# A change to a kernel

A Trainium2 kernel in Tile for eight cores. Each change is traced through the code before it is run; then its result is given, and at the end why.

## The inputs

From the reference program:

~~~python
kernel_name = 'mk_flamingo_gated_d1_seqx_r4_a6f72b'
~~~

The reference program's inputs, by name, type and shape, before any split over the cores:

~~~text
x: bfloat16 [4, 512, 512]
ctx_512: bfloat16 [4, 512, 128]
g_xattn: bfloat16 [1]
g_ffn: bfloat16 [1]
L0_xattn_W_k: bfloat16 [128, 128]
L0_xattn_b_k: bfloat16 [128]
L0_xattn_ln_gamma: bfloat16 [512]
L0_xattn_ln_beta: bfloat16 [512]
L0_ffn_gate_weight: bfloat16 [8, 512]
L0_ffn_w_gate: bfloat16 [8, 352, 512]
L0_ffn_w_up: bfloat16 [8, 352, 512]
L0_ffn_w_down: bfloat16 [8, 512, 352]
L0_ffn_sw_gate: bfloat16 [704, 512]
L0_ffn_sw_up: bfloat16 [704, 512]
L0_ffn_sw_down: bfloat16 [512, 704]
~~~

## The kernel

This version passes the check below.

~~~python
from concourse import bass, mybir
from concourse.libnrt import (
    PhysicalAddress,
    get_dma_mask_from_physical,
    logical_to_physical_core_id,
)
F32 = mybir.dt.float32
BF = mybir.dt.bfloat16
I32 = mybir.dt.int32
ALU = mybir.AluOpType
ACTF = mybir.ActivationFunctionType
AX = mybir.AxisListType
C8 = ("core_a", "core_b", "hbm")
E, CAP = 8, 128
FT = (128, 128, 96)
S512 = 512 ** -0.5
def input_shard_spec():
    return {
        "x": (("core_a", "core_b"), "hbm", None),
        "ctx_512": (("core_a", "core_b"), None, None),
        "L0_ffn_w_gate": (C8, None, None),
        "L0_ffn_w_up": (C8, None, None),
        "L0_ffn_w_down": (C8, None, None),
        "L0_ffn_sw_gate": ("hbm", ("core_a", "core_b")),
        "L0_ffn_sw_up": ("hbm", ("core_a", "core_b")),
        "L0_ffn_sw_down": (("core_a", "core_b"), "hbm"),
    }
def kernel(tc, ins, outs):
    nc = tc.nc
    V, S, G, PE, SP = nc.vector, nc.scalar, nc.gpsimd, nc.tensor, nc.sync
    out = outs[0]
    groups = [list(range(8))]
    with tc.sbuf_pool(name="sb", bufs=1) as sb, tc.sbuf_pool(name="wk", bufs=2) as wk, \
            tc.psum_pool(name="pt", bufs=2) as ptr, tc.psum_pool(name="pm", bufs=1) as pmm:
        def tile(shape, dt, name):
            return sb.tile(shape, dt, name=name)
        mm = [pmm.tile([128, 512], F32, name=f"mm{i}") for i in range(4)]
        acc = [pmm.tile([128, 512], F32, name=f"acc{i}") for i in range(2)]
        turn = [0]
        def bank():
            turn[0] += 1
            return mm[turn[0] % 4]
        def tp():
            return ptr.tile([128, 1024], BF, name="tp", tag="tp")
        x_sb = tile([128, 2, 512], BF, "x_sb")
        ctx_sb = tile([128, 4, 128], BF, "ctx_sb")
        w_sb = tile([128, 128], BF, "w_sb")
        gam = tile([128, 512], BF, "gam")
        bet = tile([128, 512], BF, "bet")
        gx = tile([128, 2], BF, "gx")
        gw_sb = tile([8, 512], BF, "gw_sb")
        sg_sb = tile([88, 4, 128], BF, "sg_sb")
        su_sb = tile([88, 4, 128], BF, "su_sb")
        sd_sb = tile([128, 352], BF, "sd_sb")
        wg_sb = tile([128, 3, 512], BF, "wg_sb")
        wu_sb = tile([128, 3, 512], BF, "wu_sb")
        wd_sb = tile([128, 4, 352], BF, "wd_sb")
        SP.dma_start(out=x_sb[:], in_=ins["x"][0].rearrange("(i p) h -> p i h", p=128))
        S.dma_start(out=ctx_sb[:], in_=ins["ctx_512"][0].rearrange("(j p) c -> p j c", p=128))
        SP.dma_start(out=sg_sb[:], in_=ins["L0_ffn_sw_gate"].rearrange("(m p) h -> p m h", p=88))
        SP.dma_start(out=su_sb[:], in_=ins["L0_ffn_sw_up"].rearrange("(m p) h -> p m h", p=88))
        ident = tile([128, 128], BF, "ident")
        V.memset(ident[:], 0.0)
        G.affine_select(out=ident[:], in_=ident[:], compare_op=ALU.not_equal, fill=1.0, base=0,
                        pattern=[[-1, 128]], channel_multiplier=1)
        G.dma_start(out=w_sb[:], in_=ins["L0_xattn_W_k"][:, :])
        onesm = tile([128, 128], BF, "onesm")
        V.memset(onesm[:], 1.0 / 512)
        ones1 = tile([128, 128], BF, "ones1")
        V.memset(ones1[:], 1.0)
        nhalf = tile([128, 1], F32, "nhalf")
        V.memset(nhalf[:], -0.5)
        ebase = tile([128, 16], F32, "ebase")
        V.memset(ebase[:], 2.718281828459045)
        warm = tile([128, 1], F32, "warm")
        S.activation(warm[:], nhalf[:], ACTF.Exp)
        for t in mm:
            V.memset(t[:], 0.0)
        G.dma_start(out=gx[:, 0:1], in_=ins["g_xattn"][:].unsqueeze(0).to_broadcast([128, 1]))
        G.dma_start(out=gx[:, 1:2], in_=ins["g_ffn"][:].unsqueeze(0).to_broadcast([128, 1]))
        G.dma_start(out=gam[:], in_=ins["L0_xattn_ln_gamma"][:].unsqueeze(0).to_broadcast([128, 512]))
        G.dma_start(out=bet[:], in_=ins["L0_xattn_ln_beta"][:].unsqueeze(0).to_broadcast([128, 512]))
        G.dma_start(out=gw_sb[:], in_=ins["L0_ffn_gate_weight"][:, :])
        for m in range(3):
            for dst, nm in ((wg_sb, "L0_ffn_w_gate"), (wu_sb, "L0_ffn_w_up")):
                SP.dma_start(out=dst[0:FT[m], m, :], in_=ins[nm][0, 128 * m:128 * m + FT[m], :])
            if m == 0:
                SP.dma_start(out=sd_sb[:], in_=ins["L0_ffn_sw_down"][:, :])
        SP.dma_start(out=wd_sb[:], in_=ins["L0_ffn_w_down"][0].rearrange("(c p) f -> p c f", p=128))
        mS = tile([128, 2, 352], BF, "mS")
        mSD = tile([128, 3, 128], BF, "mSD")
        mG = [tile([128, 4, 2, fm], BF, f"mG{m}") for m, fm in enumerate(FT)]
        mD = [tile([128, 3, 128], BF, f"mD{h}") for h in range(4)]
        aS = tile([128, 8, 2, 352], BF, "aS")
        aSD = tile([128, 8, 3, 128], BF, "aSD")
        aGt = [tile([128, 64 * fm + 128 - fm], BF, f"aG{m}") for m, fm in enumerate(FT)]
        aG = [t[:, 0:64 * fm].rearrange("p (r f) -> p r f", r=8) for t, fm in zip(aGt, FT)]
        V.memset(aGt[2][:, 64 * 96:], 0.0)
        aD = [tile([128, 8, 3, 128], BF, f"aD{h}") for h in range(4)]
        o_sb = tile([128, 2, 2, 256], BF, "o_sb")
        o_all = tile([128, 2, 8, 2, 256], BF, "o_all")
        def flat(ap):
            n = len(ap.shape) - 1
            names = " ".join("abcd"[:n])
            return ap.rearrange(f"p {names} -> p ({names})") if n > 1 else ap
        def flat8(ap):
            n = len(ap.shape) - 2
            names = " ".join("abcd"[:n])
            return ap.rearrange(f"p r {names} -> p r ({names})") if n > 1 else ap
        V.memset(mSD[96:128, 2, :], 0.0)
        for h in range(4):
            V.memset(mD[h][96:128, 2, :], 0.0)
        utri = tile([128, 128], BF, "utri")
        G.affine_select(out=utri[:], in_=ones1[:], compare_op=ALU.is_gt, fill=0.0, base=0,
                        pattern=[[1, 128]], channel_multiplier=-1)
        iota = tile([128, 512], F32, "iota")
        G.iota(iota[:], pattern=[[1, 512]], base=0, channel_multiplier=0, allow_small_or_imprecise_dtypes=True)
        iotab = tile([128, CAP], BF, "iotab")
        G.tensor_copy(iotab[:], iota[:, 0:CAP])
        pieces = [(mS, flat8(aS[:])), (mSD, flat8(aSD[:]))] + [(mG[m], aG[m]) for m in range(3)] + \
            [(mD[h], flat8(aD[h][:])) for h in range(4)]
        with tc.collective(replica_groups=groups, shared_outs=[a for _, a in pieces] + [o_all[:]],
                           sems=len(pieces) + 2) as cc:
            tg = tile([128, 2], F32, "tg")
            S.activation(tg[:], gx[:], ACTF.Tanh)
            tgx, tgf = tg[:, 0:1], tg[:, 1:2]
            xT = tile([128, 4, 256], BF, "xT")
            p = tp()
            for j in range(4):
                for i in range(2):
                    PE.transpose(p[:, j * 256 + i * 128:j * 256 + i * 128 + 128],
                                 x_sb[:, i, j * 128:(j + 1) * 128], ident[:])
            V.tensor_copy(xT[:, 0:2, :].rearrange("p a b -> p (a b)"), p[:, 0:512])
            S.copy(xT[:, 2:4, :].rearrange("p a b -> p (a b)"), p[:, 512:1024])
            p_mean = bank()
            for j in range(4):
                PE.matmul(p_mean[:, 0:128], onesm[:], ctx_sb[:, j, :], start=(j == 0), stop=(j == 3))
            for j in range(4):
                PE.matmul(p_mean[:, 128:129], ctx_sb[:, j, :], onesm[:, 0:1], start=(j == 0), stop=(j == 3))
            p_c = tp()
            for j in range(4):
                PE.transpose(p_c[:, j * 128:(j + 1) * 128], ctx_sb[:, j, :], ident[:])
            cmean = tile([128, 129], F32, "cmean")
            V.tensor_copy(cmean[:], p_mean[:, 0:129])
            ctxc = tile([128, 4, 128], BF, "ctxc")
            V.tensor_tensor(ctxc[:], ctx_sb[:], cmean[:, 0:128].unsqueeze(1).to_broadcast([128, 4, 128]), ALU.subtract)
            p_a = bank()
            PE.matmul(p_a[:, 0:128], w_sb[:], w_sb[:], start=True, stop=True)
            a_sb = tile([128, 128], BF, "a_sb")
            S.copy(a_sb[:], p_a[:, 0:128])
            ctxcT = tile([128, 512], BF, "ctxcT")
            V.tensor_scalar(ctxcT[:], p_c[:, 0:512], cmean[:, 128:129], None, ALU.subtract)
            p_u = bank()
            for j in range(4):
                PE.matmul(p_u[:, 0:256], ctxc[:, j, :], xT[:, j, :], start=(j == 0), stop=(j == 3))
            uT = tile([128, 256], BF, "uT")
            S.copy(uT[:], p_u[:, 0:256])
            p_ac = bank()
            PE.matmul(p_ac[:], a_sb[:], ctxcT[:], start=True, stop=True)
            acT = tile([128, 512], BF, "acT")
            V.tensor_copy(acT[:], p_ac[:])
            epsb, m2, nb = [], [], []
            for i in range(2):
                st = wk.tile([128, 6], F32, name="st")
                mv = wk.tile([128, 2], F32, name="mv")
                V.bn_stats(st[:], x_sb[:, i, :])
                V.bn_aggr(mv[:], st[:])
                eb = tile([128, 1], F32, f"epsb{i}")
                V.tensor_scalar(eb[:], mv[:, 1:2], 1e-5, 512e-6, ALU.add, ALU.mult)
                epsb.append(eb)
                a = tile([128, 1], F32, f"m2{i}")
                V.scalar_tensor_tensor(a[:], tgx, 1.0 / 512, mv[:, 0:1], ALU.mult, ALU.add)
                b = tile([128, 1], F32, f"nb{i}")
                V.tensor_scalar(b[:], a[:], -S512, None, ALU.mult)
                m2.append(a)
                nb.append(b)
            x2 = tile([128, 2, 512], F32, "x2")
            xhi = tile([128, 2, 512], BF, "xhi")
            xlo = tile([128, 2, 512], BF, "xlo")
            xhT = tile([128, 4, 256], BF, "xhT")
            xlT = tile([128, 4, 256], BF, "xlT")
            lows = []
            for i in range(2):
                p_s = bank()
                PE.matmul(p_s[:], uT[:, i * 128:(i + 1) * 128], acT[:], start=True, stop=True)
                junk = wk.tile([128, 512], BF, name="junk")
                ssq = wk.tile([128, 1], F32, name="ssq")
                S.activation(junk[:], p_s[:], ACTF.Square, scale=S512, accum_out=ssq[:])
                v = wk.tile([128, 1], F32, name="v")
                V.tensor_scalar(v[:], ssq[:], epsb[i][:], None, ALU.add)
                r = wk.tile([128, 1], F32, name="r")
                G.tensor_tensor(r[:], v[:], nhalf[:], ALU.pow)
                zt = wk.tile([128, 512], F32, name="zt")
                V.scalar_tensor_tensor(zt[:], p_s[:], r[:], gam[:], ALU.mult, ALU.mult)
                mx = wk.tile([128, 1], F32, name="mx")
                V.tensor_tensor_reduce(zt[:], zt[:], bet[:], 1.0, -3.0e38, ALU.add, ALU.max, mx[:])
                nmx = wk.tile([128, 1], F32, name="nmx")
                V.tensor_scalar_mul(nmx[:], mx[:], -1.0)
                ex = wk.tile([128, 512], F32, name="ex")
                sm = wk.tile([128, 1], F32, name="sm")
                S.activation(ex[:], zt[:], ACTF.Exp, bias=nmx[:], accum_out=sm[:])
                rs = wk.tile([128, 1], F32, name="rs")
                V.reciprocal(rs[:], sm[:])
                V.tensor_mul(rs[:], rs[:], tgx)
                V.scalar_tensor_tensor(x2[:, i, :], ex[:], rs[:], x_sb[:, i, :], ALU.mult, ALU.add)
                junk2 = wk.tile([128, 512], BF, name="junk")
                var = wk.tile([128, 1], F32, name="var")
                S.activation(junk2[:], x2[:, i, :], ACTF.Square, scale=S512, bias=nb[i][:], accum_out=var[:])
                v2 = wk.tile([128, 1], F32, name="v2")
                V.tensor_scalar_add(v2[:], var[:], 1e-5)
                r2 = wk.tile([128, 1], F32, name="r2")
                G.tensor_tensor(r2[:], v2[:], nhalf[:], ALU.pow)
                V.tensor_scalar(xhi[:, i, :], x2[:, i, :], m2[i][:], r2[:], ALU.subtract, ALU.mult)
                lows.append(r2)
                p = tp()
                for k in range(4):
                    PE.transpose(p[:, k * 128:(k + 1) * 128], xhi[:, i, k * 128:(k + 1) * 128], ident[:])
                V.tensor_copy(xhT[:, :, i * 128:(i + 1) * 128], p[:, 0:512].rearrange("p (k t) -> p k t", k=4))
            flip = [0]
            def evac(dst, src):
                flip[0] ^= 1
                if flip[0]:
                    V.tensor_copy(dst, src)
                else:
                    S.copy(dst, src)
            def gather(n):
                m_, a_ = pieces[n]
                inc = cc.remote_dma_broadcast_einops(a_, flat(m_[:]), remote_sem=cc.sems[n],
                                                     repeat="R p f -> S p R f")
                cc.wait_inc(cc.sems[n], inc, acquire=[a_])
            p = tp()
            for q, t in enumerate((sg_sb, su_sb)):
                for m in range(4):
                    o = q * 352 + m * 88
                    PE.transpose(p[:, o:o + 88], t[:, m, :], ident[0:88, 0:88])
            evac(flat(mS[:]), p[:, 0:704])
            gather(0)
            p = tp()
            for m, fm in enumerate(FT):
                PE.transpose(p[0:fm, m * 128:(m + 1) * 128], sd_sb[:, 128 * m:128 * m + fm], ident[:])
            evac(mSD[:, 0:2, :].rearrange("p a b -> p (a b)"), p[:, 0:256])
            evac(mSD[0:96, 2, :], p[0:96, 256:384])
            gather(1)
            for m, fm in enumerate(FT):
                p = tp()
                for k in range(4):
                    for q, t in enumerate((wg_sb, wu_sb)):
                        o = (k * 2 + q) * fm
                        PE.transpose(p[:, o:o + fm], t[0:fm, m, k * 128:(k + 1) * 128], ident[0:fm, 0:fm])
                evac(flat(mG[m][:]), p[:, 0:8 * fm])
                gather(2 + m)
            for h in range(4):
                p = tp()
                for m, fm in enumerate(FT):
                    PE.transpose(p[0:fm, m * 128:(m + 1) * 128], wd_sb[:, h, 128 * m:128 * m + fm], ident[:])
                evac(mD[h][:, 0:2, :].rearrange("p a b -> p (a b)"), p[:, 0:256])
                evac(mD[h][0:96, 2, :], p[0:96, 256:384])
                gather(5 + h)
            for i in range(2):
                nm = wk.tile([128, 1], F32, name="nm")
                V.scalar_tensor_tensor(nm[:], m2[i][:], -1.0, lows[i][:], ALU.mult, ALU.mult)
                xf = wk.tile([128, 512], F32, name="ex")
                S.activation(xf[:], x2[:, i, :], ACTF.Identity, scale=lows[i][:], bias=nm[:])
                G.tensor_tensor(xlo[:, i, :], xf[:], xhi[:, i, :], ALU.subtract)
                p = tp()
                for k in range(4):
                    PE.transpose(p[:, k * 128:(k + 1) * 128], xlo[:, i, k * 128:(k + 1) * 128], ident[:])
                S.copy(xlT[:, :, i * 128:(i + 1) * 128], p[:, 0:512].rearrange("p (k t) -> p k t", k=4))
            gwT = tile([128, 4, 8], BF, "gwT")
            p = tp()
            for k in range(4):
                PE.transpose(p[:, k * 8:(k + 1) * 8], gw_sb[:, k * 128:(k + 1) * 128], ident[0:8, 0:8])
            V.tensor_copy(flat(gwT[:]), p[:, 0:32])
            iota8 = iota[:, 0:8].unsqueeze(1).to_broadcast([128, 2, 8])
            p_l = bank()
            for i in range(2):
                for n, src in enumerate((xhT, xlT)):
                    for k in range(4):
                        PE.matmul(p_l[:, i * 8:i * 8 + 8], src[:, k, i * 128:(i + 1) * 128], gwT[:, k, :],
                                  start=(n == 0 and k == 0), stop=(n == 1 and k == 3))
            lg = tile([128, 2, 8], F32, "lg")
            V.tensor_copy(flat(lg[:]), p_l[:, 0:16])
            m8 = tile([128, 2, 8], F32, "m8")
            i8 = tile([128, 2, 8], mybir.dt.uint32, "i8")
            for i in range(2):
                V.max_with_indices(out_max=m8[:, i, :], out_indices=i8[:, i, :], in_=lg[:, i, :])
            i8f = tile([128, 2, 8], F32, "i8f")
            V.tensor_copy(i8f[:], i8[:])
            es = tile([128, 2, 2, 8], F32, "es")
            ls = tile([128, 2, 2, 8], F32, "ls")
            for s in range(2):
                V.tensor_tensor(es[:, s], iota8, i8f[:, :, s:s + 1].to_broadcast([128, 2, 8]), ALU.is_equal)
                V.tensor_tensor(ls[:, s], iota8, i8f[:, :, s:s + 1].to_broadcast([128, 2, 8]), ALU.is_gt)
            mx2 = tile([128, 2, 2, 8], BF, "mx2")
            V.tensor_tensor(mx2[:, :, 0, :], es[:, 0], es[:, 1], ALU.add)
            V.tensor_tensor(mx2[:, :, 1, :], ls[:, 0], ls[:, 1], ALU.add)
            dd = tile([128, 2, 8], F32, "dd")
            V.tensor_tensor(dd[:], m8[:], m8[:, :, 0:1].to_broadcast([128, 2, 8]), ALU.subtract)
            el = tile([128, 2, 8], F32, "el")
            G.tensor_tensor(flat(el[:]), ebase[:], flat(dd[:]), ALU.pow)
            p_pos = bank()
            PE.matmul(p_pos[:, 0:8], utri[:], mx2[:, 0, 0, :], start=True, stop=True)
            PE.matmul(p_pos[:, 8:16], ones1[:], mx2[:, 0, 0, :], start=True, stop=False)
            PE.matmul(p_pos[:, 8:16], utri[:], mx2[:, 1, 0, :], start=False, stop=True)
            for i in range(2):
                PE.matmul(p_pos[:, 16:32], ones1[:], mx2[:, i].rearrange("p a b -> p (a b)"),
                          start=(i == 0), stop=(i == 1))
            tab = tile([1, 16], I32, "tab")
            V.tensor_scalar(tab[:, 0:8], p_pos[0:1, 16:24], 1.0, float(CAP), ALU.max, ALU.min)
            V.tensor_copy(tab[:, 8:16], p_pos[0:1, 24:32])
            pos = tile([128, 32], F32, "pos")
            V.tensor_copy(pos[:], p_pos[:, 0:32])
            pv = pos[:, 0:16].rearrange("p (i e) -> p i e", i=2)
            pm1 = tile([128, 2, 8], F32, "pm1")
            V.scalar_tensor_tensor(pm1[:], pv, 1.0, mx2[:, :, 0, :], ALU.add, ALU.mult)
            pmb = tile([128, 2, 8], BF, "pmb")
            V.tensor_scalar_add(pmb[:], pm1[:], -1.0)
            P = tile([128, 2, 8, CAP], BF, "P")
            for i in range(2):
                V.tensor_tensor(P[:, i], iotab[:].unsqueeze(1).to_broadcast([128, 8, CAP]),
                                pmb[:, i, :].unsqueeze(2).to_broadcast([128, 8, CAP]), ALU.is_equal)
            why = "the table is clamped to this range where it is written"
            _, cnts = nc.values_load_multi_w_load_instructions(
                tab[0:1, 0:8], engines=[mybir.EngineType.PE], min_val=1, max_val=CAP,
                skip_runtime_bounds_check_because=why)
            srs = [PE.shape_register(e) for e in range(8)]
            for e0, e1 in ((0, 3), (3, 6), (6, 8)):
                PE.move_shape(srs[e0:e1], [[(1, cnts[e])] for e in range(e0, e1)])
            gs = tile([128, 6, 256], BF, "gs")
            def gate(dst, pg, pu, rows, cols):
                sl = wk.tile([128, 512], BF, name="sl")
                S.activation(sl[0:rows, 0:cols], pg, ACTF.Silu)
                V.tensor_tensor(dst, sl[0:rows, 0:cols], pu, ALU.mult)
            for ft, n in enumerate(FT):
                pg, pu = bank(), bank()
                for half in range(2):
                    for q, dst in enumerate((pg, pu)):
                        for k in range(4):
                            PE.matmul(dst[0:n, half * 256:(half + 1) * 256],
                                      aS[:, 2 * k + half, q, ft * 128:ft * 128 + n], xhT[:, k, :],
                                      start=(k == 0), stop=(k == 3))
                gate(gs[0:n, 2 * ft:2 * ft + 2, :].rearrange("p a b -> p (a b)"), pg[0:n, :], pu[0:n, :], n, 512)
            aSDv = aSD[:].rearrange("p (c s) t h -> p s t c h", s=2)
            for i in range(2):
                for t in range(6):
                    n = FT[t // 2]
                    PE.matmul(acc[i][:], gs[0:n, t, i * 128:(i + 1) * 128], aSDv[0:n, t % 2, t // 2],
                              start=(t == 0), stop=False, skip_group_check=True)
            xs = tile([128, 4, E * CAP], BF, "xs")
            for hf in range(2):
                for k in range(4):
                    p_d = bank()
                    for ee in range(4):
                        e = 4 * hf + ee
                        for i in range(2):
                            PE.matmul(p_d[:, ee * CAP:(ee + 1) * CAP].shape_from_register(srs[e]),
                                      xhi[:, i, k * 128:(k + 1) * 128],
                                      P[:, i, e, :].shape_from_register(srs[e]),
                                      start=(i == 0), stop=(i == 1), skip_group_check=True)
                    evac(xs[:, k, hf * 512:(hf + 1) * 512], p_d[:])
            gT = tile([128, 3, E * CAP], BF, "gT")
            G.memset(gT[96:128, 2, :], 0.0)
            for m, fm in enumerate(FT):
                for hf in range(2):
                    pg, pu = bank(), bank()
                    for ee in range(4):
                        e = 4 * hf + ee
                        for q, dst in enumerate((pg, pu)):
                            for k in range(4):
                                w0 = ((e * 4 + k) * 2 + q) * fm
                                PE.matmul(dst[:, ee * CAP:(ee + 1) * CAP].shape_from_register(srs[e]),
                                          aGt[m][:, w0:w0 + 128],
                                          xs[:, k, e * CAP:(e + 1) * CAP].shape_from_register(srs[e]),
                                          start=(k == 0), stop=(k == 3), skip_group_check=True)
                    gate(gT[0:fm, m, hf * 512:(hf + 1) * 512], pg[0:fm, :], pu[0:fm, :], fm, 512)
            z8 = tile([128, 2], F32, "z8")
            V.tensor_reduce(z8[:], el[:], AX.X, ALU.add)
            den = tile([128, 2], F32, "den")
            V.scalar_tensor_tensor(den[:], z8[:], 1e-20, el[:, :, 1], ALU.mult, ALU.add)
            V.tensor_scalar_add(den[:], den[:], 1.0)
            wv = tile([128, 2, 2], F32, "wv")
            V.reciprocal(wv[:, 0, :], den[:])
            V.tensor_mul(wv[:, 1, :], wv[:, 0, :], el[:, :, 1])
            t1 = tile([128, 2, 2, 8], F32, "t1")
            lp = tile([128, 2, 2], F32, "lp")
            op = tile([128, 2, 2], F32, "op")
            gp = tile([128, 2, 2], F32, "gp")
            wm = tile([128, 2, 2], F32, "wm")
            for s in range(2):
                V.tensor_tensor(t1[:, s], es[:, s], pv, ALU.mult)
            V.tensor_reduce(lp[:], t1[:], AX.X, ALU.add)
            t2 = tile([128, 2, 2, 8], F32, "t2")
            V.tensor_tensor(t2[:].rearrange("p a b e -> p (a b) e"), es[:].rearrange("p a b e -> p (a b) e"),
                            pos[:, 24:32].unsqueeze(1).to_broadcast([128, 4, 8]), ALU.mult)
            V.tensor_reduce(op[:], t2[:], AX.X, ALU.add)
            V.tensor_add(gp[:], lp[:], op[:])
            V.scalar_tensor_tensor(wm[:], lp[:], float(CAP), wv[:], ALU.is_lt, ALU.mult)
            Wm = tile([128, 2, 512], BF, "Wm")
            for i in range(2):
                wa = wk.tile([128, 512], BF, name="wa")
                wb = wk.tile([128, 512], BF, name="wb")
                V.tensor_scalar(wa[:], iota[:], gp[:, 0, i:i + 1], wm[:, 0, i:i + 1], ALU.is_equal, ALU.mult)
                V.tensor_scalar(wb[:], iota[:], gp[:, 1, i:i + 1], wm[:, 1, i:i + 1], ALU.is_equal, ALU.mult)
                V.tensor_add(Wm[:, i, :], wa[:], wb[:])
            WT = tile([128, 4, 256], BF, "WT")
            p = tp()
            for s in range(4):
                for i in range(2):
                    PE.transpose(p[:, s * 256 + i * 128:s * 256 + (i + 1) * 128], Wm[:, i, s * 128:(s + 1) * 128], ident[:])
            evac(flat(WT[:]), p[:])
            offs = []
            for eng in (mybir.EngineType.DVE, mybir.EngineType.Activation):
                _, o = nc.values_load_multi_w_load_instructions(
                    tab[0:1, 8:16], engines=[eng], min_val=0, max_val=512,
                    skip_runtime_bounds_check_because="prefix sums of at most 512 assignments")
                offs.append(o)
            yT = tile([128, 4, 512 + CAP], BF, "yT")
            G.memset(yT[:], 0.0)
            y = tile([128, 4, 512], BF, "y")
            for h in range(4):
                for hf in range(2):
                    p_y = bank()
                    for ee in range(4):
                        e = 4 * hf + ee
                        for m, fm in enumerate(FT):
                            PE.matmul(p_y[:, ee * CAP:(ee + 1) * CAP].shape_from_register(srs[e]),
                                      aD[h][:, e, m, :],
                                      gT[:, m, e * CAP:(e + 1) * CAP].shape_from_register(srs[e]),
                                      start=(m == 0), stop=(m == 2), skip_group_check=True)
                    for ee in range(4):
                        e = 4 * hf + ee
                        src = p_y[:, ee * CAP:(ee + 1) * CAP]
                        dst = yT[:, h, bass.ds(offs[h % 2][e], CAP)]
                        if h % 2 == 0:
                            V.tensor_copy(dst, src)
                        else:
                            S.copy(dst, src)
                p = tp()
                for s in range(4):
                    PE.transpose(p[:, s * 128:(s + 1) * 128], yT[:, h, s * 128:(s + 1) * 128], ident[:])
                yv = y[:, :, h * 128:(h + 1) * 128]
                pv_ = p[:, 0:512].rearrange("p (s t) -> p s t", s=4)
                if h % 2 == 0:
                    S.copy(yv, pv_)
                else:
                    V.tensor_copy(yv, pv_)
                for i in range(2):
                    for s in range(4):
                        PE.matmul(acc[i][:, h * 128:(h + 1) * 128], WT[:, s, i * 128:(i + 1) * 128],
                                  y[:, s, h * 128:(h + 1) * 128], start=False, stop=(s == 3), skip_group_check=True)
                if h % 2 == 1:
                    c = h // 2
                    for i in range(2):
                        V.scalar_tensor_tensor(o_sb[:, c, i, :], acc[i][:, c * 256:(c + 1) * 256], tgf,
                                               x2[:, i, c * 256:(c + 1) * 256], ALU.mult, ALU.add)
            ov = out[:, :, :].rearrange("b (q i p) (c h) -> p c (b q i) h", q=2, i=2, p=128, c=2)
            for c in range(2):
                s = cc.sems[len(pieces) + c]
                for arm in tc.SwitchCoreId([mybir.EngineType.Pool, mybir.EngineType.SP]):
                    me = arm.logical % 8
                    here = int(arm) % 128
                    phys = [logical_to_physical_core_id(arm.logical - me + k, arm.node_id_4 & 1, trn_type="TRN2")
                            for k in range(8)]
                    if me:
                        to = PhysicalAddress.from_phys(phys[0], node_id=arm.node_id_4)
                        cc.remote_dma(o_all[:, c, me].rearrange("p i h -> p (i h)"),
                                      o_sb[:, c].rearrange("p i h -> p (i h)"), remote_sem=s,
                                      pid=to.pnc, routing_id=to.rid,
                                      dma_engine_mask=get_dma_mask_from_physical(here, phys[0]))
                    else:
                        cc.wait_entry_barrier(synchronizes=[o_all[:, c]])
                        total = sum(bin(get_dma_mask_from_physical(phys[k], here)).count("1") for k in range(1, 8))
                        cc.wait_inc(s, total, acquire=[o_all[:, c, 1:8]])
                        SP.dma_start(out=ov[:, c, 0:2], in_=o_sb[:, c])
                        SP.dma_start(out=ov[:, c, 2:16], in_=o_all[:, c, 1:8].rearrange("p r i h -> p (r i) h"))
~~~

## The check

Each version is built for the chip and then run in the instruction-level simulator with its race detector on. The run must end, and the outputs must be finite and agree with the reference within bounds. A version can fail by a data race, a semaphore race, a deadlock, NaN or inf, wrong values, a read of memory that it has not written, or a refusal by the build. The simulator fills memory that was never written with NaN and refuses most reads of bytes that still belong to an earlier tile. Tile gives a tile its slot at its first write; tiles of one tag take their slots in the order in which the code first writes them, while other ready work may be reordered; a deadlock over slots is found when the kernel is built.

## Change 1, to the kernel above

~~~diff
--- before.py
+++ after.py
@@ -31,17 +31,22 @@
     out = outs[0]
     groups = [list(range(8))]
     with tc.sbuf_pool(name="sb", bufs=1) as sb, tc.sbuf_pool(name="wk", bufs=2) as wk, \
-            tc.psum_pool(name="pt", bufs=2) as ptr, tc.psum_pool(name="pm", bufs=1) as pmm:
+            tc.psum_pool(name="pm", bufs=1) as pmm:
         def tile(shape, dt, name):
             return sb.tile(shape, dt, name=name)
-        mm = [pmm.tile([128, 512], F32, name=f"mm{i}") for i in range(4)]
+        mm = [pmm.tile([128, 512], F32, name=f"mm{i}") for i in range(5)]
+        tw = pmm.tile([128, 512], F32, name="tw")
         acc = [pmm.tile([128, 512], F32, name=f"acc{i}") for i in range(2)]
         turn = [0]
         def bank():
             turn[0] += 1
-            return mm[turn[0] % 4]
+            return mm[turn[0] % 5]
         def tp():
-            return ptr.tile([128, 1024], BF, name="tp", tag="tp")
+            return bank()[:].bitcast(BF)
+        spin = [0]
+        def tpw():
+            spin[0] += 1
+            return (tw, acc[0], acc[1])[spin[0] % 3][:].bitcast(BF)
         x_sb = tile([128, 2, 512], BF, "x_sb")
         ctx_sb = tile([128, 4, 128], BF, "ctx_sb")
         w_sb = tile([128, 128], BF, "w_sb")
@@ -70,8 +75,6 @@
         V.memset(ones1[:], 1.0)
         nhalf = tile([128, 1], F32, "nhalf")
         V.memset(nhalf[:], -0.5)
-        ebase = tile([128, 16], F32, "ebase")
-        V.memset(ebase[:], 2.718281828459045)
         warm = tile([128, 1], F32, "warm")
         S.activation(warm[:], nhalf[:], ACTF.Exp)
         for t in mm:
@@ -183,7 +186,7 @@
             for i in range(2):
                 p_s = bank()
                 PE.matmul(p_s[:], uT[:, i * 128:(i + 1) * 128], acT[:], start=True, stop=True)
-                junk = wk.tile([128, 512], BF, name="junk")
+                junk = wk.tile([128, 512], BF, name="junk", tag="junka")
                 ssq = wk.tile([128, 1], F32, name="ssq")
                 S.activation(junk[:], p_s[:], ACTF.Square, scale=S512, accum_out=ssq[:])
                 v = wk.tile([128, 1], F32, name="v")
@@ -203,7 +206,7 @@
                 V.reciprocal(rs[:], sm[:])
                 V.tensor_mul(rs[:], rs[:], tgx)
                 V.scalar_tensor_tensor(x2[:, i, :], ex[:], rs[:], x_sb[:, i, :], ALU.mult, ALU.add)
-                junk2 = wk.tile([128, 512], BF, name="junk")
+                junk2 = wk.tile([128, 512], BF, name="junk2", tag="junkb")
                 var = wk.tile([128, 1], F32, name="var")
                 S.activation(junk2[:], x2[:, i, :], ACTF.Square, scale=S512, bias=nb[i][:], accum_out=var[:])
                 v2 = wk.tile([128, 1], F32, name="v2")
@@ -228,21 +231,21 @@
                 inc = cc.remote_dma_broadcast_einops(a_, flat(m_[:]), remote_sem=cc.sems[n],
                                                      repeat="R p f -> S p R f")
                 cc.wait_inc(cc.sems[n], inc, acquire=[a_])
-            p = tp()
+            p = tpw()
             for q, t in enumerate((sg_sb, su_sb)):
                 for m in range(4):
                     o = q * 352 + m * 88
                     PE.transpose(p[:, o:o + 88], t[:, m, :], ident[0:88, 0:88])
             evac(flat(mS[:]), p[:, 0:704])
             gather(0)
-            p = tp()
+            p = tpw()
             for m, fm in enumerate(FT):
                 PE.transpose(p[0:fm, m * 128:(m + 1) * 128], sd_sb[:, 128 * m:128 * m + fm], ident[:])
             evac(mSD[:, 0:2, :].rearrange("p a b -> p (a b)"), p[:, 0:256])
             evac(mSD[0:96, 2, :], p[0:96, 256:384])
             gather(1)
             for m, fm in enumerate(FT):
-                p = tp()
+                p = tpw()
                 for k in range(4):
                     for q, t in enumerate((wg_sb, wu_sb)):
                         o = (k * 2 + q) * fm
@@ -250,7 +253,7 @@
                 evac(flat(mG[m][:]), p[:, 0:8 * fm])
                 gather(2 + m)
             for h in range(4):
-                p = tp()
+                p = tpw()
                 for m, fm in enumerate(FT):
                     PE.transpose(p[0:fm, m * 128:(m + 1) * 128], wd_sb[:, h, 128 * m:128 * m + fm], ident[:])
                 evac(mD[h][:, 0:2, :].rearrange("p a b -> p (a b)"), p[:, 0:256])
@@ -259,9 +262,9 @@
             for i in range(2):
                 nm = wk.tile([128, 1], F32, name="nm")
                 V.scalar_tensor_tensor(nm[:], m2[i][:], -1.0, lows[i][:], ALU.mult, ALU.mult)
-                xf = wk.tile([128, 512], F32, name="ex")
+                xf = wk.tile([128, 512], F32, name="xf")
                 S.activation(xf[:], x2[:, i, :], ACTF.Identity, scale=lows[i][:], bias=nm[:])
-                G.tensor_tensor(xlo[:, i, :], xf[:], xhi[:, i, :], ALU.subtract)
+                V.tensor_tensor(xlo[:, i, :], xf[:], xhi[:, i, :], ALU.subtract)
                 p = tp()
                 for k in range(4):
                     PE.transpose(p[:, k * 128:(k + 1) * 128], xlo[:, i, k * 128:(k + 1) * 128], ident[:])
@@ -297,7 +300,7 @@
             dd = tile([128, 2, 8], F32, "dd")
             V.tensor_tensor(dd[:], m8[:], m8[:, :, 0:1].to_broadcast([128, 2, 8]), ALU.subtract)
             el = tile([128, 2, 8], F32, "el")
-            G.tensor_tensor(flat(el[:]), ebase[:], flat(dd[:]), ALU.pow)
+            S.activation(flat(el[:]), flat(dd[:]), ACTF.Exp)
             p_pos = bank()
             PE.matmul(p_pos[:, 0:8], utri[:], mx2[:, 0, 0, :], start=True, stop=True)
             PE.matmul(p_pos[:, 8:16], ones1[:], mx2[:, 0, 0, :], start=True, stop=False)
@@ -415,14 +418,15 @@
                     skip_runtime_bounds_check_because="prefix sums of at most 512 assignments")
                 offs.append(o)
             yT = tile([128, 4, 512 + CAP], BF, "yT")
-            G.memset(yT[:], 0.0)
+            for h in range(4):
+                G.memset(yT[:, h, :], 0.0)
             y = tile([128, 4, 512], BF, "y")
-            for h in range(4):
+            def down(h):
                 for hf in range(2):
                     p_y = bank()
                     for ee in range(4):
                         e = 4 * hf + ee
-                        for m, fm in enumerate(FT):
+                        for m in range(3):
                             PE.matmul(p_y[:, ee * CAP:(ee + 1) * CAP].shape_from_register(srs[e]),
                                       aD[h][:, e, m, :],
                                       gT[:, m, e * CAP:(e + 1) * CAP].shape_from_register(srs[e]),
@@ -435,11 +439,12 @@
                             V.tensor_copy(dst, src)
                         else:
                             S.copy(dst, src)
-                p = tp()
+            def combine(h):
+                p = tw[:].bitcast(BF)[:, (h % 2) * 512:(h % 2) * 512 + 512]
                 for s in range(4):
                     PE.transpose(p[:, s * 128:(s + 1) * 128], yT[:, h, s * 128:(s + 1) * 128], ident[:])
                 yv = y[:, :, h * 128:(h + 1) * 128]
-                pv_ = p[:, 0:512].rearrange("p (s t) -> p s t", s=4)
+                pv_ = p.rearrange("p (s t) -> p s t", s=4)
                 if h % 2 == 0:
                     S.copy(yv, pv_)
                 else:
@@ -453,6 +458,14 @@
                     for i in range(2):
                         V.scalar_tensor_tensor(o_sb[:, c, i, :], acc[i][:, c * 256:(c + 1) * 256], tgf,
                                                x2[:, i, c * 256:(c + 1) * 256], ALU.mult, ALU.add)
+            down(0)
+            down(1)
+            combine(0)
+            down(2)
+            combine(1)
+            down(3)
+            combine(2)
+            combine(3)
             ov = out[:, :, :].rearrange("b (q i p) (c h) -> p c (b q i) h", q=2, i=2, p=128, c=2)
             for c in range(2):
                 s = cc.sems[len(pieces) + c]
~~~

### Trace

1. The diff, hunk by hunk.
   - PSUM: the `pt` pool goes. `mm` grows from 4 to 5 banks, `tw` is new and `acc` stays at 2. `tp()` returns a bf16 view of the next `mm` bank, and `tpw()` rotates over `acc[0]`, `acc[1]` and `tw`.
   - `ebase` goes (64 bytes); `el` is now `S.activation(..., ACTF.Exp)`.
   - `junk` and `junk2` take tags `junka` and `junkb`, where one tag `junk` served both.
   - The weight transposes use `tpw()`.
   - `xf` is named `xf` where it was `ex`, and its subtraction moves from GpSimd to VectorE.
   - `yT` is cleared per `h`. The output loop becomes `down(h)` and `combine(h)`, interleaved, with `combine` transposing into halves of `tw`.

2. PSUM banks. Each `[128, 512]` F32 tile is 2048 bytes, one bank: 5 + 1 + 2 = 8. Earlier it was 2 + 4 + 2 = 8. It fits.

3. Does the rotation hand out a bank whose earlier contents are still to be read in code order? `turn` begins at 0.
   - Calls 1 to 6 are xT mm1, p_mean mm2, p_c mm3, p_a mm4, p_u mm0, p_ac mm1. `p_c` is read before call 8 returns mm3.
   - In the row loop p_s and tp are calls 7 to 10: mm2, mm3, mm4, mm0.
   - The xlo transposes are 11 and 12, gwT is 13 (mm3), p_l 14 (mm4), p_pos 15 (mm0).
   - The shared gates are 16 to 21, p_d 22 to 29, the routed gates 30 to 41, WT 42 (mm2), p_y 43 to 50.
   
   No handle survives five further calls, and the tracked dependencies order each reuse.

4. Do the shape-register matmuls expose stale bits? `evac(..., p_d[:])` reads all 512 columns although only `cnts[e]` per block are written. `for t in mm: V.memset(t[:], 0.0)` covers all five banks. Later leftovers may be bf16 pairs read as F32. The upper half of such a word is a finite bf16 with the same exponent field, so the word is finite. Stale `xs` and `gT` columns are not consumed past the count, and stale `yT` columns are overwritten by the next expert or, for the last expert, lie past the 512 columns that `combine` reads. This closes.

5. Are `tw` and `acc`, which nobody clears, read unwritten? `spin` 1, 2, 3 gives acc[1], tw, acc[0], since the index is `spin % 3`; nine uses end on acc[0].
   - mS writes 8 × 88 = 704 columns and reads 704.
   - mSD writes 256 full columns plus rows 0:96 of 256:384, and reads just those.
   - mG writes and reads 8·fm columns.
   - `combine` writes and reads one half of 512.
   
   All bytes are written first.

6. Written bits in `acc`. The Trainium skill's PSUM page says a 2-byte transpose clears the bank's bits and overwrites. The first shared down matmul has `start=(t == 0)` over all 512 columns, so it restarts the bank after the weight transposes. Later `start=False` matmuls add, and no transpose touches `acc` afterwards.

7. The interleave. `down(0)` and `down(1)` precede `combine(0)`; the last calls are `down(3)`, `combine(2)`, `combine(3)`. Each `combine(h)` follows its `down(h)`, and `o_sb` column block c is written when h is 1 and 3, after both its halves. The halves of `tw` share a bank with ScalarE or VectorE reads, but same-bank pairs of two engines are serialized within a tensor. `yT[:, h, ...]` is cleared by four memsets before the dynamic writes. No fault here.

8. Operands. Exp on `dd` has inputs at most 0. `V.tensor_tensor` on `xf` and `xhi` reads SBUF at partition 0 for both. The bf16 views match the transposes' input dtype.

9. SBUF space. Growth is two new 1024-byte and 2048-byte tags at bufs=2, 6144 bytes less 64. Is that within room? The `sb` tiles have distinct names, each with its own slot. Sizes per partition, small tiles rounded to 32 bytes, run cumulatively:
   - through `bet` 5376; through `su_sb` 8480; `sd_sb` to `wd_sb` 18144; ident, ones tiles, nhalf and warm 18976;
   - `mS` and `mSD` 21152; `mG` 26784; `mD` 29856; `aS` 41120; `aSD` 47264;
   - `aGt` (16384 + 16384 + 12352) 92384; `aD` 116960; `o_sb` 119008; `o_all` 135392; utri, iota, iotab 137952;
   - tg through `acT` 144416; the six row scalars 144608; `x2`, xhi, xlo, xhT, xlT 156896;
   - gwT and the routing smalls through pmb 157952; `P` 162048; `gs` 165120; `xs` 173312; `gT` 179456;
   - weight smalls 179936; Wm and WT 184032; `yT` 189152; `y` 193248.

10. The `wk` pool per buffer: junka, junkb, sl, wa, wb are 5 × 1024 = 5120; zt, ex, xf are 3 × 2048 = 6144; thirteen small tags of 32 make 416. That is 11680, and doubled 23360. The total is 193248 + 23360 = 216608 bytes.

11. Against the limit. The Trainium skill's SBUF page gives 224 KiB active less 16 KiB of descriptor scratch, about 208 KiB, or 212992 bytes. The total is 3616 bytes above. Is that rounding? Unrounded small tiles save little more than 1 KiB, which leaves it above. The earlier kernel's sum is 193312 + 2 × (8192 + 416) = 210528, below 212992 by 2464, which agrees with its passing. The 6080-byte net growth crosses the line.

12. Weighing. The PSUM recycling, stale columns, accumulation bits and reordered tail all close. The space total is independent of schedule and met at build time: two split tags and the new `xf` tag ask for more SBUF than remains. The forecast is a refusal for lack of space; the remaining doubt is whether the builder reserves the full 16 KiB.

Verdict before the run: the build refuses it (chance of passing: 33 in 100).

### Result

The version was refused by the build.

~~~text
ValueError: Not enough space for pool "wk" with 22.8125 kb per partition, max_allocated=0 in MemoryType.SB. There was 19.125 kb per partition left
Pool allocated at kernel.py:38
~~~

## Trying a fix

Steps 9 to 12 found this: pool "wk" asks 22.8125 kb, step 10's 23360 bytes, with 19.125 kb left, 3.6875 kb short. Joining the junk tags returns only 2 kb; putting `xf` back on the `ex` slots returns 4 kb, so that line alone is undone.

~~~diff
--- before.py
+++ after.py
@@ -263,5 +263,5 @@
                 nm = wk.tile([128, 1], F32, name="nm")
                 V.scalar_tensor_tensor(nm[:], m2[i][:], -1.0, lows[i][:], ALU.mult, ALU.mult)
-                xf = wk.tile([128, 512], F32, name="xf")
+                xf = wk.tile([128, 512], F32, name="ex")
                 S.activation(xf[:], x2[:, i, :], ACTF.Identity, scale=lows[i][:], bias=nm[:])
                 V.tensor_tensor(xlo[:, i, :], xf[:], xhi[:, i, :], ALU.subtract)
~~~

The pool falls to 18.8125 kb against 19.125 kb left, so 320 bytes remain. Both `ex` tiles are last read by the `x2` writes, before either `xf` is written, and the passing kernel used this slot order. The remaining risk is a fault that the build error hid: bf16 views of `mm`, `tw` and `acc`, or the interleaved tail. The trace's walk through these looks sound. Chance of passing: 86 in 100.

The patched version passed the check.

The run confirms that `wk` now fits and that the rest of change 1 passes; it was not run on a chip. The patch cures the overflow and gives up only the separate `xf` slots, so each `xf` again waits for the last reader of an `ex` tile. No run tested the PSUM views or the interleaved tail alone. Rejoining `junka` and `junkb` would widen the narrow margin.

## Why change 1 failed

The rule that decides the case is the message's: a pool must fit in what is left of the partition. Each tag of `wk` holds `bufs=2` slots of its padded size, and the total does not depend on when the tiles live.

In the passing kernel the one `junk` tag and `name="ex"` for `xf` protected these lines: they held `wk` to 17216 bytes. The patched run shows that `name="ex"` alone is enough: with `junka` and `junkb` still split, `wk` takes 19264 bytes and fits.

On a chip. The build refuses this version, so no program exists and nothing reaches a chip.

The trace in hindsight. The forecast of a refusal was right. Steps 9 to 11 decided it, and step 9's 193248 for `sb` recounts.

Step 5 is false: "gives acc[1], tw, acc[0]" and "nine uses end on acc[0]". With `(tw, acc[0], acc[1])[spin[0] % 3]`, spins 1, 2, 3 give acc[0], acc[1], tw, and the ninth gives tw.

Step 11's "3616 bytes above" is right against its 212992, but the shortfall that the build reports is 23360 − 19584 = 3776. Adding 193248 and 19584 gives 212832, 160 below its 212992; the printed lines do not show what takes those 160. The result settles the doubt left open in step 12: by this count the full 16 KiB is withheld, and those 160 bytes besides. The patched version's pass agrees with the count.

To carry over. When a change splits a shared tag or gives a tile a new name in any pool, add the pool up again and compare it with what is left of the partition: each new tag costs its padded size times `bufs`, even where the tile is only a scratch output.
